# A change to a kernel

A Trainium2 kernel in raw Bass. Each change is traced through the code before it is run; then its result is given, and at the end why.

## The inputs

From the reference program:

~~~python
kernel_name = 'mk_gnn_preln_d4_gnn_r8_39b5a3'
~~~

The reference program's inputs, by name, type and shape:

~~~text
x: float32 [6250, 128]
src: int32 [106250]
dst: int32 [106250]
edge_attr_128: float32 [106250, 128]
edge_attr_128_n2: float32 [106250, 128]
edge_weight: float32 [106250]
L0_gnn_Wl1: float32 [128, 128]
L0_gnn_bl1: float32 [128]
L0_gnn_Wr1: float32 [128, 128]
L0_gnn_br1: float32 [128]
L0_gnn_att1: float32 [8, 16]
L0_gnn_bias1: float32 [128]
L0_gnn_Wl2: float32 [128, 64]
L0_gnn_bl2: float32 [64]
L0_gnn_Wr2: float32 [128, 64]
L0_gnn_br2: float32 [64]
L0_gnn_att2: float32 [1, 64]
L0_gnn_bias2: float32 [64]
L0_gnn_Wlin: float32 [64, 128]
L0_gnn_blin: float32 [128]
L1_gnn_W: float32 [128, 128]
L1_gnn_b: float32 [128]
L1_gnn_ln_gamma: float32 [128]
L1_gnn_ln_beta: float32 [128]
L2_gnn_W1: float32 [128, 128]
L2_gnn_b1: float32 [128]
L2_gnn_W2: float32 [128, 128]
L2_gnn_b2: float32 [128]
L2_gnn_g1: float32 [128]
L2_gnn_be1: float32 [128]
L2_gnn_W3: float32 [128, 128]
L2_gnn_b3: float32 [128]
L2_gnn_g2: float32 [128]
L2_gnn_be2: float32 [128]
L3_gnn_W_init: float32 [128, 128]
L3_gnn_W1: float32 [128, 128]
L3_gnn_b1: float32 [128]
L3_gnn_W2: float32 [128, 128]
L3_gnn_b2: float32 [128]
L3_gnn_W3: float32 [128, 128]
L3_gnn_b3: float32 [128]
~~~

## The kernel

This version passes the check below. Parts that the changes do not touch are left out, as marked.

~~~python
from contextlib import ExitStack
import numpy as np
import concourse.bass as bass
from concourse import mybir
ALU = mybir.AluOpType
ACT = mybir.ActivationFunctionType
F32 = mybir.dt.float32
I32 = mybir.dt.int32
BF16 = mybir.dt.bfloat16
AX_X = mybir.AxisListType.X
DVE = mybir.EngineType.DVE
PE = mybir.EngineType.PE
# ... lines 13 to 16 left out
N, D, E = 6250, 128, 106250
NB = -(-N // P)
# ... lines 19 to 23 left out
GT = 4
RING = 4
DEEP = 12
# ... lines 27 to 31 left out
TILES = -(-((E + NB * (P - 1)) // P) // (GT * RING)) * GT * RING
GROUPS = TILES // GT
# ... lines 34 to 38 left out
SLOPE = 0.2
NCH = 7
WMAX = D + 2 * H1 + 2
EP, EC = 125, E // 125
CB = 4
CHUNKS = -(-NB // CB)
UNITS = -(-NB // CB)
# ... lines 46 to 51 stand in the diff
LIGHT = 15
HEAVY = NB - LIGHT
assert SORT_T + NB - 1 <= TILES
NEAR_TILES = LIGHT * (SORT_T + CYCLE - 1) // CYCLE
NEAR = -(-NEAR_TILES // (2 * GT)) * 2
FAR = GROUPS - NEAR
# ... lines 58 to 68 left out
assert FAR % 2 == 0
class Sems:
    SOFT = ("gathered", "windows", "scattered", "merged")
    def __init__(self, nc, most=56):
        self.nc, self.names = nc, {}
        self.pool = [nc.alloc_semaphore(f"pool{i}") for i in range(most)]
        self.ids = range(self.pool[0].num, self.pool[0].num + most)
        assert [s.num for s in self.pool] == list(self.ids)
# ... lines 77 to 94 left out
def wait(eng, sem, value):
    if not (isinstance(value, int) and value <= 0):
        eng.wait_ge(sem, value)
def pipeline(nc, pieces):
    most = max(late for _, late in pieces)
    def step(turn, u):
        for piece, late in pieces:
            slot = (u - late) % RING
            own = turn + (u - late - slot) // RING
            q = own * RING + slot
            if isinstance(q, int) and not 0 <= q < GROUPS:
                continue
            piece(q, slot, own)
    for t in range(GROUPS + most):
        step(t // RING, t % RING)
def gnn(nc, A, out):
    S = Sems(nc)
    ve, ac, pe, po, sp = nc.vector, nc.scalar, nc.tensor, nc.gpsimd, nc.sync
    with ExitStack() as ctx:
        def sb(name, shape, dt=F32):
            return ctx.enter_context(nc.sbuf_tensor(name, shape, dt))
        def dram(name, shape, dt=F32):
            return nc.dram_tensor(name, shape, dt).ap()
        ident = sb("ident", [P, P])
# ... lines 119 to 122 left out
        before = sb("before", [P, P])
        beyond = sb("beyond", [P, GT, P])
        X = sb("X", [P, NB, D])
        ROOMS = sb("BUF", [P, 3 * NB, D])
        BUF = [ROOMS[:, i * NB:(i + 1) * NB, :] for i in range(3)]
        ACC = sb("ACC", [P, NB * WMAX])
# ... lines 129 to 155 left out
        att = sb("att", [P, D])
# ... lines 157 to 168 left out
        kept_d = dram("kept", [GROUPS, P, GT * (D + H1)])
# ... lines 170 to 176 left out
        merged = [nc.alloc_semaphore(f"merged_into_adjacency_{i}") for i in range(2)]
# ... lines 178 to 181 left out
        def psum(stack, name, shape):
            named[0] += 1
            return stack.enter_context(nc.psum_tensor(f"{name}_{named[0]}", shape, F32))
# ... lines 185 to 187 left out
        def go(eng, f, by=1):
            chain[0].run(eng, f, by=by)
# ... lines 190 to 203 left out
        def wide(a, n=NB):
            return a.unsqueeze(1).broadcast_to([P, n, a.shape[1]])
        def tall(a, width=D):
            return a.unsqueeze(2).broadcast_to([P, a.shape[1], width])
        less_mean, squares = gain[:, 0:NB], gain[:, NB:2 * NB]
        Xn, B0, B1, B2 = X[:, :, :], BUF[0][:, :, :], BUF[1][:, :, :], BUF[2][:, :, :]
# ... lines 210 to 215 left out
        def constants():
# ... lines 217 to 225 left out
            go(ve, lambda: ve.tensor_scalar(ident[:, :], iota_row[:, :], iota_col[:, 0:1], None, ALU.is_equal))
# ... lines 227 to 232 left out
        def code_columns():
            own = Chain(S("columns"))
            room = G[:, 0, :, :].rearrange("p t d -> p (t d)")
            left, bits, apart = room[:, 0:1], room[:, 8:8 + BITS], room[:, 64:64 + GT * CODE_ROWS]
            own.run(ve, lambda: ve.tensor_copy(left, iota_col[:, :]))
            own.run(ve, lambda: ve.memset(bits, 0.0))
            for b in range(BITS - 2, -1, -1):
                own.run(ve, lambda: ve.tensor_scalar(bits[:, b:b + 1], left, float(P // 2), 0.5, ALU.is_ge, ALU.subtract))
                own.run(ve, lambda: ve.scalar_tensor_tensor(left, bits[:, b:b + 1], -float(1 << b), left, ALU.mult, ALU.add))
            own.run(ve, lambda: ve.tensor_scalar(bits, bits, 4.0, None, ALU.mult))
            own.run(ve, lambda: ve.memset(bits[:, BITS - 1:BITS], 1.0))
            own.run(ve, lambda: ve.memset(apart, 0.0))
            for t in range(GT):
                at = t * (CODE_ROWS + BITS)
                own.run(ve, lambda: ve.tensor_copy(apart[:, at:at + BITS], bits))
            with ExitStack() as ps:
                columns = psum(ps, "columns", [P, GT, P])
                for t in range(GT):
                    own.run(pe, lambda: pe.matmul(columns[0:CODE_ROWS, t, :], apart[:, t * CODE_ROWS:(t + 1) * CODE_ROWS],
                                                  ident[:, :], start=True, stop=True))
                own.run(ve, lambda: ve.tensor_copy(COLUMNS[0:CODE_ROWS, :, :], columns[0:CODE_ROWS, :, :]))
        def sort_edges():
# ... lines 255 to 258 left out
            here = BUF[0][:, :, :].rearrange("p b d -> p (b d)")
            after = BUF[1][:, :, :].rearrange("p b d -> p (b d)")
            junk = BUF[2][:, :, :].rearrange("p b d -> p (b d)")
# ... lines 262 to 280 left out
            go(ve, lambda: ve.tensor_reduce(cnt[0:EP, NB:NB + 1], junk[0:EP, 0:EC], AX_X, ALU.add))
# ... lines 282 to 290 left out
            for n, t in enumerate(range(BY_VECTOR - 1, NB)):
                wait(ac, S("short"), n - 1)
                ac.activation(short[:, n % 2, :], block, ACT.Relu, bias=thr[0:EP, t:t + 1], scale=-1.0,
# ... lines 294 to 307 left out
            unsorted = nc.values_load(FLAG[0:1, 0:1], min_val=0, max_val=1,
                                      skip_runtime_bounds_check_because="it is a minimum with 1")
# ... lines 310 to 312 left out
        def counting_sort():
# ... lines 314 to 316 left out
            oh_b, oh_a = BUF[0][:, 0, :], BUF[0][:, 1, 0:NA]
            oh_bT, oh_aT, same = BUF[0][:, 2, :], BUF[0][:, 3, :], BUF[0][:, 4, :]
            pair_t = BUF[0][:, 5:7, :].rearrange("p a d -> p (a d)")
            d_i, b_i, a_i, s_i, pos_i, pos_d = (BUF[0][:, 7, j:j + 1].bitcast(I32) for j in range(6))
            w_t, b_f, a_f, pos = (BUF[0][:, 7, j:j + 1] for j in range(8, 12))
# ... lines 322 to 332 left out
            with ExitStack() as ps:
                pa, pb, pc = (psum(ps, f"ps{j}", [P, 512]) for j in range(3))
                def looped(body, steps, start):
                    with nc.Fori(0, SORT_T) as k:
                        c = Chain(lap, k * steps + start, lambda eng: settle(eng, "sync") if eng is sp else None)
# ... lines 338 to 356 left out
                def place(k, c):
# ... lines 358 to 363 left out
                    c.run(pe, lambda: pe.transpose(pa[:, 0:P], pair_t[:, 0:D], ident[:, :]))
                    c.run(ve, lambda: ve.tensor_copy(pair_t[:, 0:D], pa[:, 0:P]))
                    c.run(pe, lambda: pe.transpose(pa[:, 0:P], oh_b, ident[:, :]))
                    c.run(ve, lambda: ve.tensor_copy(oh_bT, pa[:, 0:P]))
                    c.run(pe, lambda: pe.matmul(pa[0:NA, 0:P], oh_a, ident[:, :], start=True, stop=True))
# ... lines 369 to 376 left out
                    c.run(ve, lambda: ve.tensor_reduce(pos, same[:, 0:NA], AX_X, ALU.add))
# ... lines 378 to 397 left out
                def turn_back(k, c):
                    rows, cols = pair_t[:, 0:D], pair_t[:, D:2 * D]
                    c.run(sp, lambda: sp.dma_start(rows, pair_s[bass.ds(k * P, P), 0:D]), by=16)
                    c.run(pe, lambda: pe.transpose(pa[:, 0:P], rows, ident[:, :]))
# ... lines 402 to 405 left out
        def turned_round(number, starts):
# ... lines 407 to 409 left out
            for copy, given in ((twice, number), (begins, starts)):
                go(ve, lambda: ve.tensor_copy(copy.rearrange("p (t b) -> p t b", t=2), wide(given[:, 0:CYCLE], 2)))
# ... lines 412 to 415 left out
            go(ve, lambda: ve.tensor_reduce(best, load_of, AX_X, ALU.max))
# ... lines 417 to 421 left out
            def first_block(eng, kind):
                wait(eng, chain[0].sem, chain[0].n)
                return nc.values_load(FLAG[0:1, 1:2], engines=(kind,), min_val=0, max_val=CYCLE - 1,
                                      skip_runtime_bounds_check_because="it is the place of a maximum over 48")
# ... lines 426 to 435 left out
        def tile_tables():
# ... lines 437 to 490 left out
            cube = BUF[2][:, 0:TCOL * NB * 2 // P + 1, :].rearrange("p b d -> p (b d)")
# ... lines 492 to 495 left out
            go(ve, lambda: ve.tensor_reduce(blk, le, AX_X, ALU.add))
            go(ve, lambda: ve.tensor_scalar(blk, blk, -1.0, None, ALU.add))
            go(ve, lambda: ve.tensor_tensor(part, le, step.unsqueeze(1).broadcast_to([P, TCOL, NB]), ALU.mult))
            go(ve, lambda: ve.tensor_reduce(edge, part, AX_X, ALU.add))
            go(ve, lambda: ve.tensor_tensor(part, le, filled.unsqueeze(1).broadcast_to([P, TCOL, NB]), ALU.mult))
            go(ve, lambda: ve.tensor_reduce(rank, part, AX_X, ALU.add))
# ... lines 502 to 515 left out
            def by_steps(given, steps, most):
                go(ve, lambda: ve.tensor_tensor(part, le, steps.unsqueeze(1).broadcast_to([P, TCOL, NB]), ALU.mult))
                go(ve, lambda: ve.tensor_reduce(given, part, AX_X, ALU.add))
                go(ve, lambda: ve.tensor_tensor(given, given, kk, ALU.add))
                go(ve, lambda: ve.tensor_scalar(given, given, float(most), None, ALU.min))
# ... lines 521 to 538 left out
            with ExitStack() as ps:
                rows = psum(ps, "rows", [1, 3, 1024])
                for n, (col, tab) in enumerate(((blk, BLOCK), (cell, START), (room, ROOM))):
# ... lines 542 to 627 left out
            for rows, tab in ((local_d.rearrange("(g p) e -> p g e", p=P), local_b), (rows_w[0], key), (rows_w[1], wt),
                              (open_d.rearrange("(g p e) -> p g e", g=TCOL, p=P), pen_open),
                              (close_d.rearrange("(g p e) -> p g e", g=TCOL, p=P), pen_close)):
                sp.dma_start(rows, tab).then_inc(S("tables"), 16)
            with ExitStack() as ps:
# ... lines 633 to 643 left out
                for k, (rows, tab, known) in enumerate(to_turn):
                    ve.wait_ge(S("table_turned"), k + 1)
                    ve.tensor_copy(tab[:, 0:TTAB], turned[k % 4][:, 0:TTAB]).then_inc(S("taken"), 1)
# ... lines 647 to 725 left out
        def dense(src, weight, dst, K=D, M=D, bias_of=None, scale=None, prepare=None, store=None,
# ... lines 727 to 735 left out
            with ExitStack() as ps:
# ... lines 737 to 740 left out
                pe.wait_ge(S("weights"), 16 * (1 if bias_of is None else 2))
# ... lines 742 to 753 left out
                def turn(c, half):
# ... lines 755 to 764 left out
                    ac.activation(tT[half][0:K, :], tp[half][0:K, 0:NCH * P], func, **given).then_inc(copied, 1)
# ... lines 766 to 814 left out
        def two_dense(name, H, C, K, XL, XR, tab, rstd=None, blend=None):
            W = H * C
# ... lines 817 to 827 left out
            with ExitStack() as ps:
# ... lines 829 to 833 left out
                def loads():
# ... lines 835 to 838 left out
                    sp.dma_start(att[:, 0:W], spread(A[f"L0_gnn_att{name}"].rearrange("h c -> (h c)"), W)
                                 ).then_inc(S("att"), 16)
                    sp.dma_start(attc[0:W, :], A[f"L0_gnn_att{name}"].rearrange("h (c a) -> (h c) a", a=1)
                                 ).then_inc(S("att"), 16)
# ... lines 843 to 853 left out
                def mix(c):
# ... lines 855 to 865 left out
                    ve.tensor_tensor(m, m, wide(bias[:, 0:K], chunk(c)[0]), ALU.add).then_inc(S("mixed"), 1)
# ... lines 867 to 913 left out
                def attention():
# ... lines 915 to 919 left out
                    ve.wait_ge(S("att"), 32)
# ... lines 921 to 972 left out
        def gather(tab, rows, width, q, wait_for):
# ... lines 974 to 982 left out
        def one_hot(tile, k, j, weighted=False):
# ... lines 984 to 1025 left out
        def merge(groups):
            for n in range(sent[0], min(sent[0] + groups, FAR)):
                g, own, other = merge_turn(n), merged[n % 2], merged[(n + 1) % 2]
                wait(po, own, 16 * GT * (n // 2))
# ... lines 1030 to 1036 left out
                for k in range(g * GT, (g + 1) * GT):
                    po.indirect_dma_start(adj_flat, bass.IndirectOffsetOnAxis(ap=PLACE[:, k:k + 1], axis=0),
                                          TOTAL[:, k:k + 1], None, compute_op=ALU.add).then_inc(own, 16)
# ... lines 1040 to 1046 left out
        def mixed_pass(xw, scale, result, ring_at, beside):
# ... lines 1048 to 1061 left out
            with ExitStack() as ps:
# ... lines 1063 to 1112 left out
                def square():
# ... lines 1114 to 1122 left out
                    assert done == NB
                    ac.wait_ge(S("squared"), NB)
                def on_vector():
# ... lines 1126 to 1141 left out
                    assert done == len(PARTS)
# ... lines 1143 to 1170 left out
        def three_passes(less_mean, rstd):
# ... lines 1172 to 1182 left out
            assert spare + GT * P <= TTAB
# ... lines 1184 to 1187 left out
            first, nexts = wmat, [wbias, gain, att, ident]
# ... lines 1189 to 1200 left out
            assert places[-1] < ends[DENSE - 2]
# ... lines 1202 to 1209 left out
            def chunk(k):
                b, w = PARTS[k]
                return w, slice(b, b + w), slice(b * P, (b + w) * P)
            with ExitStack() as ps:
# ... lines 1214 to 1237 left out
                def prepare():
                    for t in range(KS + 2):
                        if t < KS:
                            pe.wait_ge(S("staged"), t + 1)
                            wait(pe, S("copied"), t - 1)
                            for j in range(chunk(t)[0]):
                                last = pe.transpose(turned[t % 2][:, j * P:(j + 1) * P], T[t % 2][:, j * P:(j + 1) * P],
                                                    ident[:, :])
# ... lines 1246 to 1272 left out
                def loop_product(p, i):
# ... lines 1274 to 1277 left out
                    for j in range(w):
                        last = pe.matmul(hidden[m % 2][:, j * P:(j + 1) * P], xws[p][:, at.start + j, :], ident[:, :],
# ... lines 1280 to 1337 left out
                def hots(m):
# ... lines 1339 to 1341 left out
                    for j in range(GT):
                        last = one_hot(HOTS[m % 2], m % NEAR * GT, j, weighted=True)
# ... lines 1344 to 1403 left out
                def copy_hidden(c):
                    cols = chunk(c)[0] * P
                    ac.wait_ge(S("hidden"), c + 1)
                    ac.activation(HT[:, chunk(c)[2]], hidden[c % 2][:, 0:cols], ACT.Copy).then_inc(S("hidden_copied"), 1)
# ... lines 1408 to 1439 left out
                def copy_loop(p, i):
# ... lines 1441 to 1443 left out
                    ac.activation(rows[p][:, at, :].rearrange("p b d -> p (b d)"), hidden[m % 2][:, 0:w * P], ACT.Copy
# ... lines 1445 to 1476 left out
        def pair_pass(acc):
# ... lines 1478 to 1487 left out
            assert len(HOTS) == HD
            coded = CODES[:, :, :].rearrange("p r e -> p (r e)")[0:CODE_ROWS, 0:CD * P].rearrange(
                "p (r e) -> p r e", r=CD)
            unsorted = nc.values_load(FLAG[0:1, 0:1], engines=(SP,), min_val=0, max_val=1,
                                      skip_runtime_bounds_check_because="it is a minimum with 1")
# ... lines 1493 to 1495 left out
            with ExitStack() as ps:
# ... lines 1497 to 1508 left out
                def fetch_all(pairs):
                    cells = pairs.rearrange("(c p) d -> c p d", p=P)
                    for g in range(SPOT_GROUPS):
                        at = nc.values_load_multi_w_load_instructions(
                            START[0:1, bass.ds(g * GT, GT)], engines=(SP,), min_val=0, max_val=CELLS - 1,
                            skip_runtime_bounds_check_because="a spot's cell is a minimum with the last one")[1]
# ... lines 1515 to 1563 left out
                def products(q, slot, turn):
                    rooms = nc.values_load_multi_w_load_instructions(
                        ROOM[0:1, bass.ds(q * GT, GT)], engines=(PE,), min_val=0, max_val=V_ROOMS - 1,
                        skip_runtime_bounds_check_because="a tile's room is a spot's last bits")[1]
# ... lines 1568 to 1594 left out
                for u in range(GROUPS + ADD_LATE):
                    for piece, late in ((fetch_codes, 0), (meet, HOT_LATE), (times_w, W_LATE), (add, ADD_LATE),
                                        (sum_up, SUM_LATE), (gelu, SUM_LATE), (hots, HOT_LATE), (times_base, BASE_LATE),
                                        (products, PRODUCT_LATE)):
                        if 0 <= u - late < GROUPS:
                            piece(u - late, 0, 0)
# ... lines 1601 to 1607 stand in the diff
            FREE, HD, LD = 4, 6, 8
            HOTS_LATE, PICK_LATE, BEND_LATE, TURN_LATE, ROWS_LATE = 3, 4, 7, 8, 11
            KD = 4
            area = BUF[2][:, :, :]
            LOC = area[:, 0:3 * GT, :].rearrange("p b e -> p (b e)").bitcast(BF16).rearrange(
                "p (r t e) -> p r t e", r=6, t=GT)
            KEYS = area[:, 3 * GT:7 * GT, :].rearrange("p (r t) d -> p r t d", r=KD)
            WROW = [area[P // 4 * i:P // 4 * i + 1, 7 * GT:8 * GT, :] for i in range(KD)]
            JUNK = area[:, 8 * GT:9 * GT + GT // 2, :].rearrange("p b d -> p (b d)").bitcast(BF16).rearrange(
                "p (r t d) -> p r t d", r=3, t=GT)
            LROW = [area[P // 4 * (i % 4):P // 4 * (i % 4) + TH, 9 * GT + 2 + i // 4, :] for i in range(LD)]
            SMALL = area[:, 10 * GT:12 * GT, :].rearrange("p b e -> p (b e)")[:, 0:2 * GT * W].rearrange(
                "p (r x) -> p r x", r=2)
            four = G[:, :, :, :].rearrange("p r t d -> p (r t d)")[:, 0:4 * GT * P].rearrange(
                "p (r t e) -> p r t e", r=4, t=GT)
# ... lines 1623 to 1628 stand in the diff
            LOGIT = whole[:, :, GT * W:]
            weighted = ACC[:, DEEP * GT * (W + H):DEEP * GT * (W + H) + GT * W].rearrange("p (t w) -> p t w", t=GT)
            with ExitStack() as ps:
                picked = [psum(ps, f"picked{i}", [P, GT * P]) for i in range(FREE)]
                lrows = psum(ps, "lrow", [P, 4 * P])
                lrow = [lrows[P // 4 * i:P // 4 * i + TH, i * P:(i + 1) * P] for i in range(4)]
                later_mask = psum(ps, "later_mask", [P, GT, P])
                wspread = [psum(ps, f"wspread{i}", [P, GT, P]) for i in range(2)]
                def gather_rows(q, slot, turn):
                    gather(tab, R, W, q, lambda: wait(po, S(f"kept{q % DEEP}"), 16 * (q // DEEP)))
# ... lines 1639 to 1643 left out
                def turned_hots(q, slot, turn):
                    ac.wait_ge(S(f"locals{q % 6}"), 16 * (q // 6 + 1))
                    wait(ac, S("picked"), q - HD + 1)
                    ac.activation(OHT[q % HD], LOC[:, q % 6], ACT.Abs, scale=-1.0, bias=iota_col[:, 0:1]
                                  ).then_inc(S("gap"), 1)
                    ac.wait_ge(S("gap"), q + 1)
                    ac.activation(OHT[q % HD], OHT[q % HD], ACT.Relu, scale=-1.0, bias=1.0).then_inc(S("oht"), 1)
                def pick(q, slot, turn):
# ... lines 1652 to 1654 left out
                    for j in range(GT):
                        z = picked[q % FREE][:, j * W:(j + 1) * W]
                        m = pe.matmul(z, OHT[q % HD][:, j, :],
                                      XR[:, bass.ds(blocks[j], 1), 0:W].rearrange("p a d -> p (a d)"), start=True, stop=True)
# ... lines 1659 to 1664 left out
                def scale_down(q, slot, turn):
                    ac.wait_ge(S("summed"), q + 1)
                    wait(ac, S("leaky"), q - 1)
                    ac.activation(SMALL[:, q % 2], picked[q % FREE][:, 0:GT * W], ACT.Copy, scale=SLOPE
                                  ).then_inc(S("scaled"), 1)
                def leaky(q, slot, turn):
                    z = picked[q % FREE][:, 0:GT * W]
                    ve.wait_ge(S("scaled"), q + 1)
                    ve.tensor_tensor(z, z, SMALL[:, q % 2], ALU.max).then_inc(S("leaky"), 1)
# ... lines 1674 to 1679 stand in the diff
                    ve.wait_ge(S("weighed"), q + 1)
# ... lines 1681 to 1686 stand in the diff
                    pe.matmul(lrow[q % 4], LOGIT[:, q % DEEP, :], ident[:, :], start=True, stop=True
                              ).then_inc(S("lrow"), 1)
                def copy_rows(q, slot, turn):
                    ac.wait_ge(S("lrow"), q + 1)
                    wait(ac, S(f"stored{q % LD}"), 16 * runs * (q // LD))
                    ac.activation(LROW[q % LD], lrow[q % 4], ACT.Copy).then_inc(S("lcopied"), 1)
                def fetch_keys(q, slot, turn):
                    if q % 2 or q // 2 >= len(own):
                        return
                    n, g = q // 2, own[q // 2]
                    wait(sp, S("twins"), 2 * GT * (n - KD + 1))
# ... lines 1698 to 1701 left out
                def spread_weights(q, slot, turn):
                    if q % 2 or q // 2 >= len(own):
# ... lines 1704 to 1706 left out
                    wait(pe, S("twins"), 2 * GT * (n - 1))
                    pe.matmul(wspread[n % 2][:, :, :].rearrange("p t e -> p (t e)"), ones[P // 4 * (n % KD):P // 4 * (n % KD) + 1, :],
                              WROW[n % KD].rearrange("p t e -> p (t e)"), start=True, stop=True
                              ).then_inc(S("wspread"), 1)
                def twins(q, slot, turn):
                    if q == 2 * len(own):
                        put_aside()
                    if q // 2 >= len(own):
                        return
                    n, g = q // 2, own[q // 2]
                    ve.wait_ge(S(f"keys{n % KD}"), 32 * (n // KD + 1))
                    ve.wait_ge(S("wspread"), n + 1)
                    for j in range(GT // 2 * (q % 2), GT // 2 * (q % 2 + 1)):
                        k, at = g * GT + j, 2 * (n * GT + j)
                        wait(ve, S("twins"), at - 2)
                        ve.scalar_tensor_tensor(JUNK[:, at % 3, 0:j + 1, :], KEYS[:, n % KD, 0:j + 1, :], KEY[:, k:k + 1],
                                                wspread[n % 2][:, 0:j + 1, :], ALU.is_equal, ALU.mult,
                                                accum_out=TOTAL[:, k:k + 1]).then_inc(S("twins"), 1)
                        wait(ve, S("twins"), at - 1)
                        ve.scalar_tensor_tensor(JUNK[:, (at + 1) % 3, j:GT, :], KEYS[:, n % KD, j:GT, :], KEY[:, k:k + 1],
                                                later_mask[:, 0:GT - j, :], ALU.is_equal, ALU.mult,
                                                accum_out=LATER[:, k:k + 1]).then_inc(S("twins"), 1)
                def put_aside():
                    cols = slice(own[0] * GT, (own[-1] + 1) * GT)
                    ve.wait_ge(S("twins"), 2 * GT * len(own))
# ... lines 1732 to 1738 left out
                    middle = (own[0] + own[-1] + 1) // 2
                    for s, e, i in ((own[0], middle, 0), (middle, own[-1] + 1, 1)):
# ... lines 1741 to 1746 left out
                def fill_one(q, slot, turn):
# ... lines 1748 to 1750 left out
                    if half or not 0 <= b < HEAVY:
                        return
                    assert not units_left
                    if b == 0:
                        ac.wait_ge(filled, 16 * (len(UNIT_LIST) + 1))
                    ac.dma_start(adj[b // CB, :, LIGHT + b, b % CB * P:(b % CB + 1) * P], ident[:, :]).then_inc(filled, 16)
                def keep(q, slot, turn):
                    sp.wait_ge(S("logits"), q + 1)
# ... lines 1759 to 1769 left out
                                         ).then_inc(S(f"stored{q % LD}"), 16)
                ve.tensor_copy(later_mask[:, :, :], beyond[:, :, :]).then_inc(S("masked"), 1)
                ve.wait_ge(S("masked"), 1)
                if not half:
                    places_in_adjacency()
# ... lines 1775 to 1781 stand in the diff
                po.wait_ge(filled, 16 * (len(UNIT_LIST) + 1 + HEAVY))
                merge(MERGES[half][0])
# ... lines 1784 to 1795 stand in the diff
            opens, closes = (BUF[i][:, :, :].rearrange("p b d -> p (b d)").bitcast(BF16)[:, 0:L] for i in (2, 1))
            pieces = 5 if H > 1 else 2
            size, room = L // pieces, 3 * 512
            assert L % 2 == 0 and L % pieces == 0 and size <= room
            ends = st[0]
# ... lines 1801 to 1819 stand in the diff
                     for k in (reversed(range(pieces)) if flip else range(pieces))]
            def load_runs():
                for i, cols in enumerate(HALVES):
                    sp.dma_start(run[:, cols], in_dram[:, cols]).then_inc(S(f"run{i}"), 16)
            def load_pens():
                for i, cols in enumerate(HALVES):
# ... lines 1826 to 1834 left out
            def put_pens(pens):
                for n, (flip, full, k) in enumerate(turns):
                    if flip:
                        ac.wait_ge(S("closes"), 16 * H)
                    else:
                        ac.wait_ge(S(f"opens{((k + 1) * size - 1) // (L // 2)}"), 16 * H)
# ... lines 1841 to 1843 left out
                    ac.activation(pens[:, n % 2, 0:size], given, ACT.Copy, **more).then_inc(S("pens"), 1)
            def carried(flip, lines):
                last = run[:, 0:1] if flip else run[:, L - 1:L]
                go(ve, lambda: ve.tensor_reduce(ends[:, 1:2], sums_of_pens[flip], AX_X, ALU.add))
# ... lines 1848 to 1850 left out
                for n in range(2):
                    go(pe, lambda: pe.matmul(lines[0:1, n * P:(n + 1) * P], ends[:, n:n + 1], ident[:, :],
# ... lines 1853 to 1867 left out
            def scans(pens, lines):
                for n, (flip, full, k) in enumerate(turns):
                    turn = (lambda t: t[:, ::-1]) if flip else (lambda t: t)
                    at = slice(k * size, (k + 1) * size)
# ... lines 1872 to 1877 left out
                    if not flip:
                        ve.wait_ge(S(f"run{(at.stop - 1) // (L // 2)}"), 16)
# ... lines 1880 to 1883 left out
                    ve.tensor_tensor_scan(data, pen, data, initial, ALU.add, ALU.max).then_inc(S("scanned"), 1)
                    if not full and k == (0 if flip else pieces - 1):
                        ve.wait_ge(S("scanned"), n + 1)
                        carried(flip, lines)
                    if flip and full and at.start <= L // 2 < at.stop or flip and full and not k:
                        half = 1 if k else 0
# ... lines 1890 to 1896 stand in the diff
                lines = psum(ps, "lines", [P, 3 * P])
                put_pens(pens)
                scans(pens, lines)
            sp.wait_ge(S("maxima"), 32)
            end()
        def gat_sums(acc, H, C, weights):
            W = H * C
# ... lines 1904 to 1906 left out
            RHS = BUF[2][:, :, :].rearrange("p b d -> p (b d)")[:, 0:RING * GT * WIDE].rearrange(
                "p (r t w) -> p r t w", r=RING, t=GT)
            at = -(-RING * GT * WIDE // P)
            HOT = BUF[2][:, at:at + RING * GT, :].rearrange("p (r t) d -> p r t d", r=RING)
            at += RING * GT
            MX = BUF[2][0:TH, at:at + RING, :]
            DIF = BUF[2][:, at + RING:at + 2 * RING, 0:TH].rearrange("p r (t h) -> p r t h", h=H)
            by_group = head_d[0:H * TILES * P].rearrange("(h g t e) -> g t h e", h=H, t=GT, e=P)
            whole, R, LOGIT = ring(W, H)
            with ExitStack() as ps:
# ... lines 1917 to 1932 left out
                def turn_max(q, slot, turn):
                    pe.wait_ge(S(f"max{slot}"), 16 * (1 if H == 1 else GT) * (turn + 1))
                    wait(pe, S("mfirst"), q - 1)
                    m = pe.matmul(mcol[slot % 2][:, 0:TH], MX[:, slot, :], ident[0:TH, 0:TH], start=True, stop=True)
# ... lines 1937 to 1939 left out
                def hots(q, slot, turn):
                    wait(ac, S("summed"), q - RING + 1)
                    for j in range(GT):
                        ac.activation(HOT[:, slot, j, :], iota_row[:, :], ACT.Abs, scale=-1.0,
                                      bias=LOCAL[:, bass.ds(q * GT + j, 1)]).then_inc(S("gap"), 1)
                def exps(q, slot, turn):
# ... lines 1946 to 1948 left out
                    ac.activation(HOT[:, slot], HOT[:, slot], ACT.Relu, scale=-1.0, bias=1.0
                                  ).then_inc(S("hot"), 1)
                def weight_column(q, slot, turn):
                    if weights:
                        ve.tensor_copy(RHS[:, slot, :, W + 2 * H], WEIGHT[:, bass.ds(q * GT, GT)]
                                       ).then_inc(S("weighted"), 1)
# ... lines 1955 to 1963 left out
                def rows(q, slot, part):
                    ve.wait_ge(S("exp"), q + 1)
                    half = slice(part * GT // 2, (part + 1) * GT // 2)
                    ve.tensor_tensor(RHS[:, slot, half, 0:W].rearrange("p t (h c) -> p t h c", h=H),
                                     R[:, slot, half, 0:W].rearrange("p t (h c) -> p t h c", h=H),
                                     RHS[:, slot, half, W:W + H].unsqueeze(3).broadcast_to([P, GT // 2, H, C]),
# ... lines 1970 to 1974 left out
                def products(q, slot, turn):
# ... lines 1976 to 1978 left out
                    if weights:
                        pe.wait_ge(S("weighted"), q + 1)
# ... lines 1981 to 2010 left out
                ve.wait_ge(S("added"), GROUPS * GT)
            S.end_stage()
        def gat_layer(name, H, C, K, tab, XL, XR, rstd=None, blend=None):
            W = H * C
            half = int(name) - 1
            WA = W + 2 * H + half
            acc = ACC[:, 0:NB * WA].rearrange("p (b w) -> p b w", b=NB)
# ... lines 2018 to 2026 stand in the diff
            sp.dma_start(bias[:, 0:W], spread(A[f"L0_gnn_bias{name}"], W)).then_inc(S("bias_row"), 16)
            merge(MERGES[half][3])
            go(ve, lambda: ve.tensor_scalar(m_all, acc[:, :, W:W + H], 0.5, None, ALU.is_gt))
            go(ve, lambda: ve.tensor_scalar(m_all, m_all, -1.0, BIG, ALU.add, ALU.mult))
            go(ve, lambda: ve.tensor_tensor(m_e, acc[:, :, W + H:W + 2 * H], m_all, ALU.add))
# ... lines 2032 to 2043 left out
            return acc, c_e, c_s, H, C
        def into_layer_1(acc, c_e, c_s):
            room = B2.rearrange("p b d -> p (b d)")
            half = CB * C2
            full = CB * P
            MIX, EXP, POS, T = ([room[:, (2 * i + n) * half:(2 * i + n + 1) * half] for n in range(2)] for i in range(4))
            EXP2, POS2, JOIN, Z = ([room[:, 8 * half + (2 * i + n) * full:8 * half + (2 * i + n + 1) * full] for n in range(2)]
# ... lines 2051 to 2058 left out
            def chunk(c):
                blocks = min(CB, NB - c * CB)
                return blocks, slice(c * CB, c * CB + blocks)
            def up_to(c):
                return min(NB, CB * (c + 1))
            with ExitStack() as ps:
# ... lines 2065 to 2068 left out
                def loads():
# ... lines 2070 to 2072 left out
                    sp.dma_start(att[:, :], spread(A["L1_gnn_ln_gamma"], D)).then_inc(S("for_layer_1"), 16)
# ... lines 2074 to 2100 left out
                def turn(c):
                    pe.wait_ge(S("staged"), c + 1)
                    wait(pe, S("copied"), c - 1)
                    for j in range(chunk(c)[0]):
                        m = pe.transpose(tp[c % 2][0:C2, j * P:(j + 1) * P], T[c % 2][:, j * C2:(j + 1) * C2], ident[:, :])
                    m.then_inc(S("turned"), 1)
                def copy(c):
# ... lines 2108 to 2110 left out
                    ac.activation(XT[0:C2, c % 2, 0:cols], tp[c % 2][0:C2, 0:cols], ACT.Copy, bias=-1.0).then_inc(S("copied"), 1)
# ... lines 2112 to 2150 left out
                def turn_again(c):
                    pe.wait_ge(S("normed"), up_to(c))
                    wait(pe, S("copied_again"), c - 1)
                    for j in range(chunk(c)[0]):
                        m = pe.transpose(tp2[c % 2][:, j * P:(j + 1) * P], Z[c % 2][:, j * P:(j + 1) * P], ident[:, :])
                    m.then_inc(S("turned_again"), 1)
                def copy_again(c):
# ... lines 2158 to 2160 left out
                    ac.activation(XT2[:, c % 2, 0:cols], tp2[c % 2][:, 0:cols], ACT.Copy).then_inc(S("copied_again"), 1)
# ... lines 2162 to 2171 left out
                def scale(c):
# ... lines 2173 to 2191 left out
                def keep_roots():
                    row = tp[0]
                    go(ve, lambda: ve.tensor_copy(dinv[:, :], deg))
                    go(pe, lambda: pe.matmul(row[0:NB, 0:P], dinv[:, :], ident[:, :], start=True, stop=True))
# ... lines 2196 to 2223 left out
                for c in range(CHUNKS):
                    scale(c)
# ... lines 2226 to 2231 left out
        def into_pair_pass():
# ... lines 2233 to 2238 left out
            gamma = att[:, :]
            total, mean_2, var_2 = (st[i][:, 0:NB] for i in (0, 1, 2))
            def chunk(c):
                blocks = min(CB, NB - c * CB)
                return blocks, slice(c * CB, c * CB + blocks)
            def up_to(c):
                return min(NB, CB * (c + 1))
            with ExitStack() as ps:
# ... lines 2247 to 2277 left out
                def turn(c):
                    pe.wait_ge(S("normed"), up_to(c))
                    wait(pe, S("copied"), c - 1)
                    for j in range(chunk(c)[0]):
                        m = pe.transpose(tp[c % 2][:, j * P:(j + 1) * P], Z[c % 2][:, j * P:(j + 1) * P], ident[:, :])
                    m.then_inc(S("turned"), 1)
                def copy(c):
# ... lines 2285 to 2287 left out
                    ac.activation(XT[:, c % 2, 0:cols], tp[c % 2][:, 0:cols], ACT.Copy).then_inc(S("copied"), 1)
# ... lines 2289 to 2294 left out
                def move(c):
                    blocks, at = chunk(c)
                    ac.wait_ge(S("product"), c + 1)
                    ac.activation(B1[:, at, :], out_w[c % 2][:, 0:blocks, :], ACT.Copy).then_inc(S("moved"), 1)
                def scale(c):
# ... lines 2300 to 2334 left out
                for c in range(CHUNKS):
                    scale(c)
# ... lines 2337 to 2340 left out
        def two_norms(rows, halves):
# ... lines 2342 to 2344 left out
            parts = st[0][:, 0:6 * CHUNKS].rearrange("p (c n) -> p c n", c=CHUNKS)
            both, mean, var, less_mean = st[1][:, 0:2], st[1][:, 0:1], st[1][:, 1:2], st[1][:, 2:3]
            def chunk(c):
                blocks = min(CB, NB - c * CB)
                return blocks, slice(c * CB, c * CB + blocks), slice(c * CB * P, (c * CB + blocks) * P)
            with ExitStack() as ps:
# ... lines 2351 to 2353 left out
                def load_ahead():
                    for tile, name in zip((wmat, wbias, gain, att), ("W_init", "W1", "W2", "W3")):
# ... lines 2356 to 2359 left out
                def on_tensor():
                    for t in range(CHUNKS + 1):
                        if t < CHUNKS:
                            wait(pe, S("copied"), t - 1)
                            for j in range(chunk(t)[0]):
                                last = pe.transpose(turned[t % 2][:, j * P:(j + 1) * P], rows[:, t * CB + j, :], ident[:, :])
# ... lines 2366 to 2381 left out
                    for c in range(CHUNKS):
                        pe.wait_ge(S("bent"), CHUNKS + c + 1)
                        wait(pe, S("added"), c - 1)
                        for j in range(chunk(c)[0]):
                            b = c * CB + j
                            last = pe.transpose(back[c % 2][:, j, :], Y[1][:, b * P:(b + 1) * P], ident[:, :])
                        last.then_inc(S("back"), 1)
                def copy_turned(c):
# ... lines 2390 to 2392 left out
                    ac.activation(XT[:, c % 2, 0:cols], turned[c % 2][:, 0:cols], ACT.Copy).then_inc(S("copied"), 1)
# ... lines 2394 to 2410 left out
                def lifted(eng, m):
                    i, c = divmod(m, CHUNKS)
# ... lines 2413 to 2418 left out
                def measure(i, c):
                    low, high = c * CB * P, min(N, (c + 1) * CB * P)
                    lifted(ve, i * CHUNKS + c)
                    ve.bn_stats(parts[:, c, :], Y[i][:, low:high]).then_inc(S("measured"), 1)
# ... lines 2423 to 2430 left out
                def bend(i, c):
                    y = Y[i][:, chunk(c)[2]]
                    ac.activation(y, y, ACT.Gelu, scale=gamma[i], bias=beta[i]).then_inc(S("bent"), 1)
# ... lines 2434 to 2481 left out
        mixed_pass(accn, dinv_guarded[:, :], B0, BUF[1:],
                   (A["L1_gnn_b"], D, [lambda: ve.tensor_tensor(Xn, Xn, wide(wbias_l[:, :]), ALU.add)]))
# ... lines 2484 to 2519 left out
~~~

## The check

Each version is built for the chip and then run in the instruction-level simulator with its race detector on. The run must end, and the outputs must be finite and agree with the reference within bounds. A version can fail by a data race, a semaphore race, a deadlock, NaN or inf, wrong values, a read of memory that it has not written, or a refusal by the build. The simulator fills memory that was never written with NaN and refuses most reads of bytes that still belong to an earlier tile. The race detector takes semaphore waits and drains, with what follows from them, as order. Queue order serves between TensorE's matmuls and transposes, except in the row-tile case below; on another engine it does not order a compute instruction's write after an earlier compute instruction's read, whatever the distance. It also counts as data races, when nothing orders them, two engines on one PSUM bank and 32-partition quadrant, reads included; two matmuls from different row tiles of one tiling mode into one bank and quadrant; and two Pool instructions in which different Q7 cores both read or both write the same 16 partitions, the cores being counted from each operand's start partition. A wait on an engine's compute instruction covers its earlier compute instructions. Most reads of SBUF or PSUM bytes last written under another tensor's name are refused, padding included.

## Change 1, to the kernel above

~~~diff
--- before.py
+++ after.py
@@ -46,6 +46,7 @@
 ABLK = 64
 SPARE = ABLK - 1
 BITS = 8
+OWN_EVERY = 4
 CODE_ROWS = GT * BITS
 CD = 8
 CYCLE = NB - 1
@@ -1601,7 +1602,7 @@
                 ve.wait_ge(S("added"), GROUPS * GT)
                 sp.wait_ge(S("for_norms"), 16 * 8)
             S.end_stage()
-        def gat_logits(tab, XR, H, C, half):
+        def gat_logits(tab, XL, XR, H, C, half, self_l):
             W = H * C
             TH = GT * H
             runs = 1 if H == 1 else GT
@@ -1623,6 +1624,9 @@
             OHT = [four[:, i] for i in range(4)] + [OH[:, i] for i in range(2)]
             assert len(OHT) == HD
             own = range(NEAR + SEGMENTS[half][0], NEAR + SEGMENTS[half][1])
+            scaled_own = area[:, 8 * GT:9 * GT, :].rearrange("p b d -> p (b d)")[:, 0:CB * W].rearrange("p (b w) -> p b w", b=CB)
+            own_from = 2 * len(own) + OWN_EVERY
+            assert own_from + OWN_EVERY * (CHUNKS - 1) < GROUPS
             by_group = head_d[0:H * TILES * P].rearrange("(h g t e) -> g t h e", h=H, t=GT, e=P)
             whole = ACC[:, 0:DEEP * GT * (W + H)].rearrange("p (r x) -> p r x", r=DEEP)
             R = whole[:, :, 0:GT * W].rearrange("p r (t w) -> p r t w", t=GT)
@@ -1674,6 +1678,7 @@
                 def weigh(q, slot, turn):
                     ve.wait_ge(S("leaky"), q + 1)
                     wait(ve, S("logits"), q)
+                    wait(ve, S("own_logits"), 3 * own_before(q))
                     ve.tensor_tensor(weighted, picked[q % FREE][:, 0:GT * W].rearrange("p (t w) -> p t w", t=GT),
                                      wide(att[:, 0:W], GT), ALU.mult).then_inc(S("weighed"), 1)
                 def add_up(q, slot, turn):
@@ -1681,6 +1686,46 @@
                     wait(ve, S(f"kept{q % DEEP}"), 16 * (q // DEEP))
                     ve.tensor_reduce(LOGIT[:, q % DEEP, :], weighted.rearrange("p t (h c) -> p (t h) c", h=H), AX_X, ALU.add
                                      ).then_inc(S("logits"), 1)
+                def own_chunk(q):
+                    c, rest = divmod(q - own_from, OWN_EVERY)
+                    if rest or not 0 <= c < CHUNKS:
+                        return None
+                    blocks = min(CB, NB - c * CB)
+                    at = slice(c * CB, c * CB + blocks)
+                    return c, at, wspread[c % 2][:, :, :].rearrange("p t e -> p (t e)")[:, 0:blocks * W].rearrange(
+                        "p (b w) -> p b w", b=blocks)
+                def own_before(q):
+                    return max(0, min(CHUNKS, -(-(q - own_from) // OWN_EVERY)))
+                def own_sum(q, slot, turn):
+                    if own_chunk(q) is None:
+                        return
+                    c, at, z = own_chunk(q)
+                    pe.wait_ge(S("twins"), 2 * GT * len(own))
+                    wait(pe, S("own_logits"), 3 * (c - 1))
+                    pe.matmul(z, ident[:, :], XL[:, at, 0:W], start=True, stop=False)
+                    pe.matmul(z, ident[:, :], XR[:, at, 0:W], start=False, stop=True).then_inc(S("own_summed"), 1)
+                def own_scale(q, slot, turn):
+                    if own_chunk(q) is None:
+                        return
+                    c, at, z = own_chunk(q)
+                    ac.wait_ge(S("own_summed"), c + 1)
+                    wait(ac, S("own_logits"), 3 * c)
+                    ac.activation(scaled_own[:, 0:at.stop - at.start, :], z, ACT.Copy, scale=SLOPE
+                                  ).then_inc(S("own_scaled"), 1)
+                def own_logit(q, slot, turn):
+                    if own_chunk(q) is None:
+                        return
+                    c, at, z = own_chunk(q)
+                    blocks = at.stop - at.start
+                    ve.wait_ge(S("own_scaled"), c + 1)
+                    ve.tensor_tensor(z, z, scaled_own[:, 0:blocks, :], ALU.max).then_inc(S("own_logits"), 1)
+                    ve.wait_ge(S("own_logits"), 3 * c + 1)
+                    ve.wait_ge(S("logits"), q + 1)
+                    ve.tensor_tensor(weighted[:, 0:blocks, :], z, wide(att[:, 0:W], blocks), ALU.mult
+                                     ).then_inc(S("own_logits"), 1)
+                    ve.wait_ge(S("own_logits"), 3 * c + 2)
+                    ve.tensor_reduce(self_l[:, at, :], weighted[:, 0:blocks, :].rearrange("p b (h c) -> p b h c", h=H),
+                                     AX_X, ALU.add).then_inc(S("own_logits"), 1)
                 def turn_logits(q, slot, turn):
                     pe.wait_ge(S("logits"), q + 1)
                     wait(pe, S("lcopied"), q - 3)
@@ -1775,7 +1820,8 @@
                     codes_of_locals(JUNK[:, :, :, :].rearrange("p r t d -> p (r t d)")[:, 0:TTAB])
                 pipeline(nc, [(gather_rows, 0), (fetch_locals, 0), (fetch_keys, 0), (fill_one, 0), (turned_hots, HOTS_LATE),
                               (pick, PICK_LATE), (add_rows, BEND_LATE), (scale_down, BEND_LATE), (twins, BEND_LATE),
-                              (leaky, BEND_LATE), (weigh, BEND_LATE), (add_up, BEND_LATE), (turn_logits, TURN_LATE),
+                              (leaky, BEND_LATE), (weigh, BEND_LATE), (add_up, BEND_LATE), (own_sum, PICK_LATE),
+                              (own_scale, BEND_LATE), (own_logit, BEND_LATE), (turn_logits, TURN_LATE),
                               (spread_weights, PICK_LATE), (copy_rows, ROWS_LATE), (keep, TURN_LATE),
                               (store_rows, ROWS_LATE + 1)])
                 po.wait_ge(S("aside"), 4)
@@ -1784,12 +1830,13 @@
                 if not half:
                     for room, stores in enumerate((3, 2, 3)):
                         sp.wait_ge(S(f"codes_stored{room}"), 16 * stores)
+                ve.wait_ge(S("own_logits"), 3 * CHUNKS)
                 for s in range(DEEP):
                     sp.wait_ge(S(f"kept{s}"), 16 * (-(-(GROUPS - s) // DEEP)))
                 for s in range(LD):
                     sp.wait_ge(S(f"stored{s}"), 16 * runs * (-(-(GROUPS - s) // LD)))
             S.end_stage()
-        def edge_max(H, C, XL, XR, self_l):
+        def edge_max(H):
             chunks = P // H
             L = TILES * H
             run = ACC[:, 0:L]
@@ -1801,19 +1848,6 @@
             row = st[1]
             begin()
             in_dram = head_d[0:P * L].rearrange("(c n) -> c n", c=P)
-            W = H * C
-            beside = BUF[2][:, :, :].rearrange("p b d -> p (b d)")[:, L // 2:]
-            parts = -(-NB * W // beside.shape[1])
-            def own_logits():
-                most = -(-NB // parts)
-                for low in range(0, NB, most):
-                    at = slice(low, min(NB, low + most))
-                    n = at.stop - low
-                    z = beside[:, 0:n * W].rearrange("p (b w) -> p b w", b=n)
-                    go(ve, lambda: ve.tensor_tensor(z, XL[:, at, :], XR[:, at, :], ALU.add))
-                    go(ve, lambda: ve.scalar_tensor_tensor(z, z, SLOPE, z, ALU.mult, ALU.max))
-                    go(ve, lambda: ve.tensor_tensor(z, z, wide(att[:, 0:W], n), ALU.mult))
-                    go(ve, lambda: ve.tensor_reduce(self_l[:, at, :], z.rearrange("p b (h c) -> p b h c", h=H), AX_X, ALU.add))
             HALVES = [slice(0, L // 2), slice(L // 2, L)]
             sums_of_pens = [ends[:, 4 + i * pieces:4 + (i + 1) * pieces] for i in range(2)]
             turns = [(flip, full, k) for flip in (False, True) for full in (False, True)
@@ -1890,7 +1924,6 @@
                         sp.wait_ge(S("scanned"), n + 1)
                         sp.dma_start(in_dram[:, HALVES[half]], run[:, HALVES[half]]).then_inc(S("maxima"), 16)
             load_runs()
-            own_logits()
             load_pens()
             with ExitStack() as ps:
                 pens = psum(ps, "pens", [P, 2, room])
@@ -2018,9 +2051,9 @@
             self_l, m_e, m_all, c_e, c_s = (st[i][:, 0:NB * H].rearrange("p (b h) -> p b h", h=H)
                                             for i in (3, 0, 1, 2, 4))
             two_dense(name, H, C, K, XL, XR, tab, rstd, blend)
-            gat_logits(tab, XR, H, C, half)
+            gat_logits(tab, XL, XR, H, C, half, self_l)
             merge(MERGES[half][1])
-            edge_max(H, C, XL, XR, self_l)
+            edge_max(H)
             merge(MERGES[half][2])
             gat_sums(acc, H, C, half == 1)
             begin()
~~~

### Trace

1. Hunks in diff order.
 - `OWN_EVERY = 4` is new.
 - `gat_logits` gains `XL` and `self_l`.
 - New names are `scaled_own` (BUF[2] blocks 32 to 35), `own_from`, and an assert against GROUPS.
 - `weigh` gains a wait on `own_logits`.
 - New pieces are `own_sum` (PE into `wspread`), `own_scale` (ACT into `scaled_own`) and `own_logit` (Vector: `z`, `weighted`, `self_l`), with semaphores `own_summed`, `own_scaled` and `own_logits`.
 - The pipeline list gains them at lates 4, 7 and 7.
 - The stage end gains `ve.wait_ge(S("own_logits"), 3 * CHUNKS)`.
 - `edge_max` loses `own_logits`, `beside` and its arguments, and the call sites follow.

2. Counts. NB = 49 and CHUNKS = 13. (106250 + 49·127)//128 = 878, so TILES = 880 and GROUPS = 220. With SORT_T about 831, NEAR_TILES = 15·878//48 = 274, NEAR = 70 and FAR = 150. SEGMENTS is left out. An even split gives len(own) = 75, `own_from` = 154, and the last chunk at q = 154 + 48 = 202, below 220. The assert holds for any len(own) up to 83.

3. Shapes. `z` is `[P, blocks, W]`. `picked` and SMALL already need GT·W of at most 512, so 4·W fp32 fits one 2 KiB bank. Chunk 12 has blocks = 1 and `at` = 48:49, which stays inside NB. `scaled_own` takes CB·W of at most 512 floats from 4 blocks of 128. `weighted` has GT = 4 rows and CB = 4. The PSUM total is unchanged: 4 + 1 + 1 + 2 = 8 banks.

4. Operand legality. Vector's `max` reads `z` (PSUM) and `scaled_own` (SBUF), and the multiply reads `z` and `att`, so each has one PSUM input, as the Trainium skill's PSUM page demands. Output to PSUM is fp32. ACT reads PSUM and writes SBUF. The matmuls read SBUF fp32 and write PSUM; the first has `start=True` and the second `start=False`, in the same bank with no other group open there.

5. Does `own_sum` overwrite a `wspread` bank that `twins` still reads? Each own group makes 4·2 = 8 = 2·GT increments. `pe.wait_ge(S("twins"), 2 * GT * len(own))` therefore waits for all 600 at len 75. The last twins piece is q = 149 at u = 156, and `own_sum` of q = 154 comes at u = 158. The last `spread_weights` is q = 148, earlier on PE. Both banks are free for c = 0 and c = 1.

6. Reuse of the banks. For c = 2 the wait is `own_logits` ≥ 3, which means chunk 0's reduce is done, hence its last read of `z` too, and the ACT read through `own_scaled`. For c = 12 the wait is 33, which is chunk 10 complete. Meanwhile chunk c-1 may be under ACT or Vector in the other bank. No two engines meet in one bank.

7. `scaled_own` lies over JUNK (blocks 32 to 37), clear of WROW (28 to 31), LROW (38, 39) and SMALL (40 to 47). Can `twins` still write there when ACT writes? ACT waits `own_summed`, which follows PE's wait on all twins. Could `put_aside`, partly left out, use JUNK? It is Vector work at q = 2·len = 150, ahead of `weigh(150)`. `pick(154)` stands before `own_sum(154)` on PE and reuses picked[154 % 4], the bank of group 150. Its own wait line is left out, but that reuse needs the readers of group 150 finished, and the last of those, `weigh(150)`, follows `put_aside` on Vector. Chunk to chunk, `wait(ac, S("own_logits"), 3 * c)` covers chunk c-1's `max`.

8. `weighted` has two users. `own_logit` waits `logits` ≥ q + 1, so `add_up(q)` has read it before the own multiply writes. In the other direction, `own_before(154)` = 0, `own_before(155)` = ceil(1/4) = 1 and `own_before(158)` = 1, while `own_before(159)` = 2. Thus `weigh(155)` waits 3, chunk 0's reduce. At 203 it is ceil(49/4) = 13, so 39. The write after read is covered by a semaphore every time.

9. Vector dependencies inside a chunk: the max raises 3c + 1, which is waited; the multiply raises 3c + 2, which is waited; the reduce raises 3c + 3, which the next `weigh` awaits. All increments come from Vector, and each threshold names one. `own_summed` and `own_scaled` have one producer each, in queue order, and every value is waited on.

10. Can the queues lock? At u = 161, Vector runs `leaky(154)`, `weigh(154)`, `add_up(154)` and `own_logit(154)`. The last needs ACT's `own_scale(154)` in the same step, which needs PE's `own_sum(154)` from u = 158. PE's `own_sum` for c = 2 (q = 162, u = 166) needs chunk 0 from u = 161. PE at 158 needs twins from u = 156. Every dependency points to an earlier step or an earlier piece, so no cycle forms.

11. Contents of the moved read. XL was read in `edge_max` before, so its bytes survive `gat_logits`. An identity matmul contracts across partitions, however: would NaN in the padding rows of block 48 spread? XL comes from the same `two_dense` as XR, and XR is already contracted over partitions in `pick`, so XR's rows must be finite. XL's store lines are left out, but nothing printed leaves its padding unwritten. `ident` and `att` are already in use in this stage.

12. `self_l` is st[3], now written a stage sooner. `edge_max` is printed using st[0] and st[1]. The old code also wrote `self_l` before the scans, so it had to survive them. Whether left-out lines of `put_aside` touch st[3] is not shown; its Vector work precedes chunk 0 anyway.

13. Removed block. `own_logits` used the Vector chain ahead of `load_pens`, whose waits are left out. Its reads of XL and XR, and its `beside` area, are gone with it. The previous stage's readers end with the wait for 39 and `S.end_stage()`. `ACC`, reloaded by `load_runs`, holds `weighted`, whose last read, `add_up(219)`, also comes before `S.end_stage()`.

14. Semaphore room. Three names are added to a pool of 56. The printed names of the stage come to about 47 without the gather ones, so about 50; the exact sum cannot be formed.

15. Values: xl + xr summed in PSUM, times 0.2, max, times `att`, reduced over c. This is the same formula with ordinary fp32 differences.

16. Weighing. No fault stands in the printed lines. The riskiest access is ACT's write of `scaled_own` over JUNK, closed by PE's `twins` wait through `own_summed`. Next is the shared `weighted`, closed by `own_before` and the `logits` wait. Remaining risk lies in the pool count and left-out lines. The forecast is a pass.

Verdict before the run: it passes the check (chance of passing: 84 in 100).

### Result

The version passed the check. It also gave the right result on a Trainium2 chip.

## Why change 1 passed

A near version was refused by the build:

~~~text
AssertionError: scalar_tensor_tensor: in0 and in1 cannot both be in PSUM; an instruction reads at most one non-scalar input from PSUM (copy one to SBUF first)
  line 1812, in gat_logits: pipeline(nc, [(gather_rows, 0), (fetch_locals, 0), (fetch_keys, 0), (fill_one, 0), (turned_hots, HOTS_LATE),
  line 110, in pipeline: step(t // RING, t % RING)
  line 108, in step: piece(q, slot, own)
  line 1712, in own_logit: ve.scalar_tensor_tensor(z, z, SLOPE, z, ALU.mult, ALU.max).then_inc(S("own_logits"), 1)
~~~

From that version to this one:

~~~diff
--- before.py
+++ after.py
@@ -1625,4 +1625,5 @@
             assert len(OHT) == HD
             own = range(NEAR + SEGMENTS[half][0], NEAR + SEGMENTS[half][1])
+            scaled_own = area[:, 8 * GT:9 * GT, :].rearrange("p b d -> p (b d)")[:, 0:CB * W].rearrange("p (b w) -> p b w", b=CB)
             own_from = 2 * len(own) + OWN_EVERY
             assert own_from + OWN_EVERY * (CHUNKS - 1) < GROUPS
@@ -1704,18 +1705,26 @@
                     pe.matmul(z, ident[:, :], XL[:, at, 0:W], start=True, stop=False)
                     pe.matmul(z, ident[:, :], XR[:, at, 0:W], start=False, stop=True).then_inc(S("own_summed"), 1)
+                def own_scale(q, slot, turn):
+                    if own_chunk(q) is None:
+                        return
+                    c, at, z = own_chunk(q)
+                    ac.wait_ge(S("own_summed"), c + 1)
+                    wait(ac, S("own_logits"), 3 * c)
+                    ac.activation(scaled_own[:, 0:at.stop - at.start, :], z, ACT.Copy, scale=SLOPE
+                                  ).then_inc(S("own_scaled"), 1)
                 def own_logit(q, slot, turn):
                     if own_chunk(q) is None:
                         return
                     c, at, z = own_chunk(q)
-                    whole_z = weighted[:, 0:at.stop - at.start, :]
-                    ve.wait_ge(S("own_summed"), c + 1)
-                    ve.scalar_tensor_tensor(z, z, SLOPE, z, ALU.mult, ALU.max).then_inc(S("own_logits"), 1)
+                    blocks = at.stop - at.start
+                    ve.wait_ge(S("own_scaled"), c + 1)
+                    ve.tensor_tensor(z, z, scaled_own[:, 0:blocks, :], ALU.max).then_inc(S("own_logits"), 1)
                     ve.wait_ge(S("own_logits"), 3 * c + 1)
                     ve.wait_ge(S("logits"), q + 1)
-                    ve.tensor_tensor(whole_z, z, wide(att[:, 0:W], at.stop - at.start), ALU.mult
+                    ve.tensor_tensor(weighted[:, 0:blocks, :], z, wide(att[:, 0:W], blocks), ALU.mult
                                      ).then_inc(S("own_logits"), 1)
                     ve.wait_ge(S("own_logits"), 3 * c + 2)
-                    ve.tensor_reduce(self_l[:, at, :], whole_z.rearrange("p b (h c) -> p b h c", h=H), AX_X, ALU.add
-                                     ).then_inc(S("own_logits"), 1)
+                    ve.tensor_reduce(self_l[:, at, :], weighted[:, 0:blocks, :].rearrange("p b (h c) -> p b h c", h=H),
+                                     AX_X, ALU.add).then_inc(S("own_logits"), 1)
                 def turn_logits(q, slot, turn):
                     pe.wait_ge(S("logits"), q + 1)
@@ -1813,5 +1822,5 @@
                               (pick, PICK_LATE), (add_rows, BEND_LATE), (scale_down, BEND_LATE), (twins, BEND_LATE),
                               (leaky, BEND_LATE), (weigh, BEND_LATE), (add_up, BEND_LATE), (own_sum, PICK_LATE),
-                              (own_logit, BEND_LATE), (turn_logits, TURN_LATE),
+                              (own_scale, BEND_LATE), (own_logit, BEND_LATE), (turn_logits, TURN_LATE),
                               (spread_weights, PICK_LATE), (copy_rows, ROWS_LATE), (keep, TURN_LATE),
                               (store_rows, ROWS_LATE + 1)])
~~~

The easiest break is the leaky step of `own_logit`, whose `z` lies in PSUM (`wspread`). It needs both z and 0.2·z. The near version wrote `ve.scalar_tensor_tensor(z, z, SLOPE, z, ALU.mult, ALU.max)`, so in0 and in1 were both in PSUM. The build refused that line: "an instruction reads at most one non-scalar input from PSUM". The Trainium skill's PSUM page states the same limit and adds that the second input is read as zeros with no error; the near version on a chip is not run.

Here `own_scale` has ScalarE write SLOPE·z to `scaled_own` in SBUF, and `ve.tensor_tensor(z, z, scaled_own[:, 0:blocks, :], ALU.max)` has one PSUM input.

The extra engine needs order, and the code gives it. `ve.wait_ge(S("own_scaled"), c + 1)` puts the max after ScalarE's read of the bank and its write. `wait(ac, S("own_logits"), 3 * c)` keeps chunk c from overwriting the copy before chunk c-1 has used it. `scaled_own` lies over JUNK; PE's wait for `2 * GT * len(own)` twins reaches ScalarE through `own_summed`. The removed `own_logits` used the same two-input form legally, because its `z` was in BUF[2], in SBUF.

The trace in hindsight. The forecast was right. Step 4 decided it: it counted one PSUM input in the max and one in the multiply, the very point of the near version's message. Steps 5 to 9 close the banks, JUNK, `weighted` and the chain; recounted, 8 increments a group, thresholds 3 and 33, and `own_before` 0, 1, 1, 2, 13 all hold. Step 2's length of 75 is assumed because SEGMENTS is left out. Step 7's view of `put_aside`, step 11's finite padding, step 12's st[3] and step 14's count of names rested on left-out lines. The pass settles those for this version: the pool sufficed, no NaN spread, and `self_l` survived.

To carry over. When an elementwise step moves from an SBUF tile to a PSUM bank, count the non-scalar PSUM inputs of each Vector instruction, the same tile named twice included. If one is copied to SBUF by another engine, check the waits in both directions on the copy and its bank.
